# A change to a kernel

A Trainium2 kernel in raw Bass for eight cores. Each change is traced through the code before it is run; then its result is given, and at the end why.

## The inputs

From the reference program:

~~~python
kernel_name = 'mk_sandwich_d1_jaxref_2048_acc702'
def setup_inputs(seed: int = 0):
    np.random.seed(seed)
    _w = jnp.asarray
    def _L0_attn_setup():
        import jax, jax.numpy as jnp
        import numpy as np
        B, L, C, K = (4, 1024, 32, 64)
        key = jax.random.key(seed)
        k1, k2, k3, k4, k5 = jax.random.split(key, 5)
        scale = 1.0 / np.sqrt(K)
        return {'x': jax.random.normal(k1, (B, L, C * K), dtype=jnp.float32), 'Wqkv': jax.random.normal(k2, (C, K, 3 * K), dtype=jnp.float32) * scale, 'bqkv': jax.random.normal(k3, (C, 3 * K), dtype=jnp.float32) * 0.02, 'Wout': jax.random.normal(k4, (K, K), dtype=jnp.float32) * scale, 'bout': jax.random.normal(k5, (K,), dtype=jnp.float32) * 0.02}
    _L0_attn_in = _L0_attn_setup()
    def _L0_ffn_setup():
        import jax, jax.numpy as jnp
        import numpy as np
        DIM_IN = 2048
        DIM_HIDDEN = 8192
        key = jax.random.key(seed)
        k_x, k_g, k_u, k_d = jax.random.split(key, 4)
        s_in = 1.0 / np.sqrt(DIM_IN)
        s_hid = 1.0 / np.sqrt(DIM_HIDDEN)
        x = jax.random.normal(k_x, (4, 2048, DIM_IN), dtype=jnp.float32)
        w_gate = jax.random.uniform(k_g, (DIM_HIDDEN, DIM_IN), jnp.float32, -s_in, s_in)
        w_up = jax.random.uniform(k_u, (DIM_HIDDEN, DIM_IN), jnp.float32, -s_in, s_in)
        w_down = jax.random.uniform(k_d, (DIM_IN, DIM_HIDDEN), jnp.float32, -s_hid, s_hid)
        return {'x': x, 'w_gate': w_gate, 'w_up': w_up, 'w_down': w_down}
    _L0_ffn_in = _L0_ffn_setup()
    _d = {
        "L0_attn_x": _L0_attn_in["x"],
        "L0_attn_Wqkv": _L0_attn_in["Wqkv"],
        "L0_attn_bqkv": _L0_attn_in["bqkv"],
        "L0_attn_Wout": _L0_attn_in["Wout"],
        "L0_attn_bout": _L0_attn_in["bout"],
        "L0_ffn_w_gate": _L0_ffn_in["w_gate"],
        "L0_ffn_w_up": _L0_ffn_in["w_up"],
        "L0_ffn_w_down": _L0_ffn_in["w_down"],
    }
    _x0 = _d["L0_attn_x"]
    _d["L0_attn_x"] = jax.random.normal(jax.random.fold_in(jax.random.key(seed), 1), (4, 4096, 2048), dtype=_x0.dtype)
    del _x0
    return _d
~~~

## The kernel

This version passes the check below. Parts that the changes do not touch are left out, as marked.

~~~python
import numpy as np
import concourse.bass as bass
import concourse.mybir as mybir
from concourse.bass_utils import run_bass_kernel_spmd
F32 = mybir.dt.float32
BF16 = mybir.dt.bfloat16
AF = mybir.ActivationFunctionType
ALU = mybir.AluOpType
NCORES = 8
D = 2048
HID = 8192
TOK = 2048
T = 128
NC = TOK // T
W = 512
NW = TOK // W
# ... lines 17 to 23 stand in the diff
NR = 4
NCAST = 8
def atoms(g):
    s = g - FFN0
    if s < 0 or s >= 64 * NW:
        return []
    w, r = divmod(s, 64)
    return [(w, a) for a in range(3 * r // 2, 3 * (r + 1) // 2)]
def piece(a):
    if a < 32:
        return "gu", 0, a
    if a < 48:
        return "down", 0, a - 32
    if a < 80:
        return "gu", 1, a - 16
    return "down", 1, a - 80
def build_program():
    nc = bass.Bass("TRN2", target_bir_lowering=False)
    xH = nc.dram_tensor("xH", [TOK, D], F32, kind="ExternalInput").ap()
# ... lines 43 to 52 left out
    x2h = nc.dram_tensor("x2h", [TOK, D], BF16, kind="Internal").ap()
    xnh = nc.dram_tensor("xnh", [TOK, D], BF16, kind="Internal").ap()
    yT = nc.dram_tensor("yT", [D, TOK], F32, kind="ExternalOutput").ap()
    yv = yT.rearrange("(fp p) tok -> p fp tok", p=128)
    A_ = nc.alloc_sbuf_tensor
# ... lines 58 to 68 left out
    xb_sb = [A_(f"xb_sb{i}", [128, NFT * T], BF16) for i in range(NX)]
    sq_sb = A_("sq_sb", [128, NFT * T], BF16)
    xn1_sb = A_("xn1_sb", [128, NFT * T], BF16)
    es_sb = A_("es_sb", [128, NE * 4096], BF16)
    q_sb = [A_(f"q_sb{i}", [128, 16 * T], BF16) for i in range(2)]
    k_sb = [A_(f"k_sb{i}", [128, 32 * T], BF16) for i in range(2)]
    v_sb = [A_(f"v_sb{i}", [128, 16 * T], BF16) for i in range(2)]
# ... lines 76 to 79 left out
    ao_sb = A_("ao_sb", [128, NFT * T], BF16)
    a_sb = {n: A_(f"a_sb{n}", [128, T], BF16) for n in (1, 2, 3)}
    b_sb = {n: A_(f"b_sb{n}", [128, T], BF16) for n in (1, 2, 3)}
    mean_sb = A_("mean_sb", [128, T], F32)
    msq_sb = A_("msq_sb", [128, T], F32)
    var_sb = A_("var_sb", [128, T], F32)
    xn2_sb = A_("xn2_sb", [128, 4 * NFT * T], BF16)
    gated_sb = A_("gated_sb", [128, 32 * W], BF16)
    y2_sb = A_("y2_sb", [128, NFT * W], BF16)
    e1_sb = A_("e1_sb", [128, W], F32)
    m_sb = [A_(f"m_sb{i}", [128, W], BF16) for i in range(2)]
    sqw_sb = [A_(f"sqw_sb{i}", [128, W], BF16) for i in range(2)]
    x2s_sb = [A_(f"x2s_sb{i}", [128, W], BF16) for i in range(2)]
    outs_sb = A_("outs_sb", [128, W], F32)
    a4_sb = A_("a4_sb", [128, W], BF16)
    b4_sb = A_("b4_sb", [128, W], BF16)
    mean4_sb = A_("mean4_sb", [128, W], F32)
    P_ = nc.alloc_psum_tensor
    fps = [P_(f"fps{i}", [128, 512], F32) for i in range(4)]
    acc = [P_(f"acc{i}", [128, 512], F32) for i in range(2)]
    mps = [P_(f"mps{i}", [128, 512], F32) for i in range(2)]
    xn2v = xn2_sb.ap().rearrange("p (c f t) -> p c f t", c=4, f=NFT)
    aov = ao_sb.ap().rearrange("p (f t) -> p f t", f=NFT)
    def es(n):
        return es_sb.ap()[:, (n % NE) * 4096:(n % NE + 1) * 4096]
    S_ = nc.alloc_semaphore
    d_wq, d_wout, d_bias = S_("d_wq"), S_("d_wout"), S_("d_bias")
    d_x = [S_(f"d_x{i}") for i in range(NX)]
# ... lines 108 to 115 stand in the diff
    d_end = [S_(f"d_end{i}") for i in range(8)]
    p_st = {n: S_(f"p_st{n}") for n in (1, 2, 3)}
    p_qkv, p_acc, p_tile, p_st4 = S_("p_qkv"), S_("p_acc"), S_("p_tile"), S_("p_st4")
    a_sq = {n: S_(f"a_sq{n}") for n in (1, 2, 3)}
    a_rs = {n: S_(f"a_rs{n}") for n in (1, 2, 3)}
    a_qkv, a_ao, a_exp, a_rz = S_("a_qkv"), S_("a_ao"), S_("a_exp"), S_("a_rz")
    a_sig, a_y2, a_sq4, a_rs4 = S_("a_sig"), S_("a_y2"), S_("a_sq4"), S_("a_rs4")
    v_init = S_("v_init")
# ... lines 124 to 132 stand in the diff
        o = 2 * 4096 + 1024 * (dt % 8)
# ... lines 134 to 143 stand in the diff
                tensor.matmul(out=mps[bank].ap()[:, 0:T], lhsT=ones_sb.ap(),
                              rhs=src.ap()[:, ft * T:(ft + 1) * T],
                              start=(ft == 0), stop=(ft == NFT - 1), skip_group_check=True)
            tensor.wait_ge(a_sq[k], c + 1)
            for ft in range(NFT):
                mm = tensor.matmul(out=mps[bank].ap()[:, T:2 * T], lhsT=ones_sb.ap(),
                                   rhs=sq_sb.ap()[:, ft * T:(ft + 1) * T],
                                   start=(ft == 0), stop=(ft == NFT - 1), skip_group_check=True)
            mm.then_inc(p_st[k], 1)
        def in_stats(c):
            tensor.wait_ge(d_x[c % NX], x_count(c))
            if c == 0:
                tensor.wait_ge(v_init, 1)
            else:
                tensor.wait_ge(a_qkv, 8 * c)
            stats(1, c, xb_sb[c % NX], 0)
        def out_stats(c):
            tensor.wait_ge(a_ao, 4 * c + 4)
# ... lines 162 to 187 stand in the diff
                        cp, r0, r1, blk = 4 * u + i, 64 * b, 64 * b + 64, 16
                    else:
                        cp, r0, r1 = 8 * (u % 2) + 4 * b + i, 0, 128
                        blk = 0 if u < 6 else 32
                    mm = tensor.matmul(
                        out=mps[b].ap()[:, i * T:(i + 1) * T],
                        lhsT=wq_sb.ap()[r0:r1, (blk + cp) * 128:(blk + cp + 1) * 128],
                        rhs=xn1_sb.ap()[r0:r1, cp * T:(cp + 1) * T],
                        start=True, stop=True)
            mm.then_inc(p_qkv, 1)
        def accumulate(n):
            half, jj = n // 8, n % 8
            tensor.wait_ge(v_p, n + 1)
            if jj == 0:
                if n == 0:
                    tensor.wait_ge(d_wout, 16)
                else:
                    tensor.wait_ge(a_ao, 2 * half)
# ... lines 206 to 211 left out
                            lhsT=wout_sb.ap()[:, 64 * par:64 * par + 64],
                            rhs=pv[:, j, par, 8 * mh:8 * mh + 8, :],
                            start=(jj == 0 and j == 0), stop=(jj == 7 and j == 1),
                            tile_position=(0, 64 * par), skip_group_check=True)
            mm.then_inc(p_acc, 1)
        def stats4(w, dt):
            tensor.wait_ge(v_y2, 16 * w + dt + 1)
            tensor.matmul(out=fps[2].ap(), lhsT=ones_sb.ap(),
                          rhs=y2_sb.ap()[:, dt * W:(dt + 1) * W],
                          start=(dt == 0), stop=(dt == NFT - 1))
            tensor.wait_ge(a_sq4, 16 * w + dt + 1)
            tensor.matmul(out=fps[3].ap(), lhsT=ones_sb.ap(), rhs=sqw_sb[dt % 2].ap(),
                          start=(dt == 0), stop=(dt == NFT - 1)).then_inc(p_st4, 1)
        def gate_up(w, a, h):
            n = 64 * w + h
            fb = 2 * (h % 2)
            for i in range(2):
                t = 192 * w + 2 * a + i
# ... lines 230 to 237 stand in the diff
                    tensor.wait_ge(v_gated, n - 1)
                if h == 32:
                    tensor.wait_ge(a_y2, 16 * w + 15 + i)
                elif h == 0 and w > 0:
                    tensor.wait_ge(v_y2, 16 * (w - 1) + 15 + i)
                elif h == 1 and w > 0:
                    tensor.wait_ge(v_ln4, 4 * (w - 1) + 3)
                for ft in range(NFT):
                    mm = tensor.matmul(out=fps[fb + i].ap(),
                                       lhsT=ring_sb[t % NR].ap()[:, ft * 128:(ft + 1) * 128],
                                       rhs=xn2v[:, :, ft, :],
                                       start=(ft == 0), stop=(ft == NFT - 1))
                mm.then_inc(p_tile, 1)
        def down(w, a, hh, dt):
            for i in range(2):
                t = 192 * w + 2 * a + i
                tensor.wait_ge(d_ring[t % NR], 16 * (t // NR + 1))
                if i == 0:
                    if dt == 0:
                        tensor.wait_ge(v_gated, 64 * w + 32 * hh + 31)
                    elif dt >= 2 and hh == 0:
                        tensor.wait_ge(a_y2, 16 * w + dt - 1)
                    elif dt >= 2:
                        tensor.wait_ge(v_y2, 16 * w + dt - 1)
                for sh in range(16):
# ... lines 263 to 265 left out
                    mm = tensor.matmul(out=fps[dt % 2].ap(),
                                       lhsT=ring_sb[t % NR].ap()[:, sh * 128:(sh + 1) * 128],
                                       rhs=gated_sb.ap()[:, ht * W:(ht + 1) * W],
                                       start=(ht == 0), stop=(ht == 31))
                mm.then_inc(p_tile, 1)
# ... lines 271 to 273 left out
            kind, hh, i = piece(a)
            if kind == "gu":
                gate_up(w, a, i)
                if i == 0 and w > 0:
                    stats4(w - 1, 14)
                    stats4(w - 1, 15)
            else:
                down(w, a, hh, i)
        in_stats(0)
        for u in range(8):
            qkv(0, u)
        for g in range(NSTEP):
            c, k = divmod(g, 16)
            if 2 <= g < NOP + 2:
                accumulate(g - 2)
            at = atoms(g)
            if at:
                ffn(*at[0])
# ... lines 292 to 305 stand in the diff
        stats4(NW - 1, 14)
        stats4(NW - 1, 15)
    def dve_program(vector):
        vector.memset(ones_sb.ap(), 1.0).then_inc(v_init, 1)
        vector.memset(cst_sb.ap()[:, 0:1], EPS)
        vector.memset(cst_sb.ap()[:, 1:2], 1.0).then_inc(v_init, 1)
        def norm_math(k, c):
            sem, n0, bank = v_ln[k], 4 * c, 1 if k == 3 else 0
            vector.wait_ge(p_st[k], c + 1)
            vector.tensor_scalar_mul(out=mean_sb.ap(), in0=mps[bank].ap()[:, 0:T],
                                     scalar1=1.0 / D).then_inc(sem, 1)
            vector.wait_ge(sem, n0 + 1)
            vector.tensor_mul(out=msq_sb.ap(), in0=mean_sb.ap(), in1=mean_sb.ap()).then_inc(sem, 1)
            vector.wait_ge(sem, n0 + 2)
            vector.scalar_tensor_tensor(out=var_sb.ap(), in0=mps[bank].ap()[:, T:2 * T],
                                        scalar=1.0 / D, in1=msq_sb.ap(), op0=ALU.mult,
# ... lines 322 to 335 stand in the diff
            q = q_sb[c % 2].ap().rearrange("p (j t) -> p j t", j=16)[:, 2 * jj:2 * jj + 2, ts]
            k = k_sb[c % 2].ap().rearrange("p (e t) -> p e t", e=32)[:, :, ts]
            s = es(n).rearrange("p (j e t) -> p j e t", j=2, e=32)
            if n % 16 == 0:
                vector.wait_ge(a_qkv, 8 * c + 6)
            if n >= NE:
                vector.wait_ge(p_acc, n - NE + 1)
            vector.tensor_tensor(out=s, in0=q.unsqueeze(2).broadcast_to([128, 2, 32, 64]),
                                 in1=k.unsqueeze(1).broadcast_to([128, 2, 32, 64]),
                                 op=ALU.mult).then_inc(v_s, 1)
        def row_sums(n):
            e = es(n).rearrange("p (j x) -> p j x", j=2)
            z = zs_sb.ap().rearrange("p (j x) -> p j x", j=2)
            vector.wait_ge(a_exp, n + 1)
            vector.tensor_add(out=z, in0=e[:, :, 0:1024], in1=e[:, :, 1024:2048]).then_inc(v_z, 1)
            for i, ww in enumerate((512, 256, 128)):
                vector.wait_ge(v_z, 5 * n + 1 + i)
                vector.tensor_add(out=z[:, :, 0:ww], in0=z[:, :, 0:ww],
# ... lines 354 to 359 left out
        def weigh(n):
# ... lines 361 to 366 left out
            if n % 16 == 0:
                vector.wait_ge(a_qkv, 8 * c + 8)
# ... lines 369 to 374 left out
            vector.tensor_tensor(out=p, in0=p,
                                 in1=u.unsqueeze(2).broadcast_to([128, 2, 32, 64]),
                                 op=ALU.mult).then_inc(v_p, 1)
        def gated(w, h):
# ... lines 379 to 383 left out
            vector.wait_ge(p_tile, 192 * w + 2 * (h + 16 * (h // 32)) + 2)
            vector.wait_ge(v_t1, n + 1)
            if h == 32:
                vector.wait_ge(p_tile, 192 * w + 96)
            elif h == 0 and w > 0:
                vector.wait_ge(p_tile, 192 * w)
            vector.tensor_mul(out=gated_sb.ap()[:, hs * W:(hs + 1) * W],
                              in0=m_sb[pb].ap(), in1=fps[fb + 1].ap()).then_inc(v_gated, 1)
        def add_half(w, dt):
            y = y2_sb.ap()[:, dt * W:(dt + 1) * W]
            vector.wait_ge(p_tile, 192 * w + 160 + 2 * dt + 2)
            if dt == 0:
                vector.wait_ge(a_y2, 16 * w + 16)
            vector.tensor_add(out=y, in0=y, in1=fps[dt % 2].ap()).then_inc(v_y2, 1)
        def out_math(w):
            n0 = 4 * w
            vector.wait_ge(p_st4, 16 * w + 16)
            vector.tensor_scalar_mul(out=mean4_sb.ap(), in0=fps[2].ap(),
                                     scalar1=1.0 / D).then_inc(v_ln4, 1)
            vector.wait_ge(v_ln4, n0 + 1)
            vector.tensor_mul(out=e1_sb.ap(), in0=mean4_sb.ap(),
                              in1=mean4_sb.ap()).then_inc(v_ln4, 1)
            vector.wait_ge(v_ln4, n0 + 2)
            vector.scalar_tensor_tensor(out=e1_sb.ap(), in0=fps[3].ap(), scalar=1.0 / D,
                                        in1=e1_sb.ap(), op0=ALU.mult,
# ... lines 409 to 433 stand in the diff
                gated(w, i)
                if i == 0 and w > 0:
                    out_math(w - 1)
                elif i == 1 and w > 0:
                    out_shift(w - 1)
            elif hh == 1:
# ... lines 440 to 445 stand in the diff
            if k == 1 and c + 1 < NC:
# ... lines 447 to 454 stand in the diff
            if late:
                ffn(*late[0])
            if g < NOP:
                row_sums(g)
            if 1 <= g <= NOP:
                weigh(g - 1)
# ... lines 461 to 478 stand in the diff
            scalar.activation(out=sq_sb.ap(), in_=src.ap(), func=AF.Square).then_inc(a_sq[k], 1)
        def in_squares(c):
# ... lines 481 to 510 stand in the diff
            scalar.wait_ge(p_qkv, 8 * c + u + 1)
            if c == 0 and u == 0:
                scalar.wait_ge(d_bias, 64)
            if c >= 2:
                if u == 0:
                    scalar.wait_ge(v_s, 16 * (c - 1))
                elif u == 6:
                    scalar.wait_ge(v_u, 16 * (c - 1))
            for b in range(2):
                for i in range(4):
                    if u < 4:
                        e = 2 * (4 * u + i) + b
                        dst, bias, col = k_sb[c % 2], bk_sb, e
                    else:
                        cp = 8 * (u % 2) + 4 * b + i
                        dst, bias, col = (q_sb[c % 2], bq_sb, cp) if u < 6 else (v_sb[c % 2], bv_sb, cp)
                    op = scalar.activation(out=dst.ap()[:, col * T:(col + 1) * T],
                                           in_=mps[b].ap()[:, i * T:(i + 1) * T],
                                           func=AF.Identity, bias=bias.ap()[:, col:col + 1])
            op.then_inc(a_qkv, 1)
# ... lines 531 to 537 stand in the diff
                    in_=acc[mh].ap().rearrange("p (m t) -> p m t", m=8), func=AF.Identity,
                    bias=bo_sb.ap()[:, 0:1]).then_inc(a_ao, 1)
        def exps(n):
            scalar.wait_ge(v_s, n + 1)
            scalar.activation(out=es(n), in_=es(n), func=AF.Exp, scale=0.125).then_inc(a_exp, 1)
        def inv_z(n):
            scalar.wait_ge(v_z, 5 * n + 5)
            if n >= 2:
                scalar.wait_ge(v_u, n - 1)
            scalar.activation(out=rz_sb[n % 2].ap(), in_=zf_sb[n % 2].ap(),
                              func=AF.Ln).then_inc(a_rz, 1)
            scalar.wait_ge(a_rz, 2 * n + 1)
            scalar.activation(out=rz_sb[n % 2].ap(), in_=rz_sb[n % 2].ap(), func=AF.Exp,
                              scale=-1.0).then_inc(a_rz, 1)
        def sigmoid(w, h):
            n, pb, fb = 64 * w + h, h % 2, 2 * (h % 2)
            scalar.wait_ge(p_tile, 192 * w + 2 * (h + 16 * (h // 32)) + 1)
            if n >= 1:
                scalar.wait_ge(a_sig, 3 * n)
            if h == 1 and w > 0:
                scalar.wait_ge(a_rs4, 2 * w)
            scalar.activation(out=e1_sb.ap(), in_=fps[fb].ap(), func=AF.Exp,
                              scale=-1.0).then_inc(a_sig, 1)
            scalar.wait_ge(a_sig, 3 * n + 1)
            scalar.activation(out=e1_sb.ap(), in_=e1_sb.ap(), func=AF.Ln,
                              bias=1.0).then_inc(a_sig, 1)
            scalar.wait_ge(a_sig, 3 * n + 2)
            if n >= 2:
                scalar.wait_ge(v_gated, n - 1)
            scalar.activation(out=m_sb[pb].ap(), in_=e1_sb.ap(), func=AF.Exp,
                              scale=-1.0).then_inc(a_sig, 1)
# ... lines 569 to 575 stand in the diff
            scalar.wait_ge(v_y2, 16 * w + dt + 1)
            if 16 * w + dt >= 2:
                scalar.wait_ge(p_st4, 16 * w + dt - 1)
            scalar.activation(out=sqw_sb[dt % 2].ap(), in_=y2_sb.ap()[:, dt * W:(dt + 1) * W],
                              func=AF.Square).then_inc(a_sq4, 1)
        def rstd4(w):
            scalar.wait_ge(v_ln4, 4 * w + 3)
            scalar.activation(out=e1_sb.ap(), in_=e1_sb.ap(), func=AF.Ln,
# ... lines 584 to 590 stand in the diff
            kind, hh, i = piece(a)
            if kind == "gu":
                if i == 0 and w > 0:
                    out_squares4(w - 1, 15)
                sigmoid(w, i)
                if i == 0 and w > 0:
                    rstd4(w - 1)
            elif hh == 0:
                keep_half(w, i)
            elif i >= 1:
                out_squares4(w, i - 1)
        in_squares(0)
        rstd(1, 0)
        for u in range(8):
            qkv(0, u)
        exps(0)
        for g in range(NSTEP):
            c, k = divmod(g, 16)
            if k == 0 and c + 1 < NC:
                in_squares(c + 1)
            elif k == 1 and c + 1 < NC:
                rstd(1, c + 1)
            if 1 <= c <= NC:
                if k == 2:
# ... lines 615 to 626 stand in the diff
            if g < NOP:
                inv_z(g)
            if k == 1 and 1 <= c <= NC:
                attn_out(c - 1, 1)
# ... lines 631 to 639 stand in the diff
        out_squares4(NW - 1, 15)
        rstd4(NW - 1)
# ... lines 642 to 648 stand in the diff
            kind, hh, i = piece(t // 2)
            if kind == "gu":
                src = (wgT if t % 2 == 0 else wuT)[i * 128:(i + 1) * 128, :]
            else:
                r0 = ((2 * hh + t % 2) * 16 + i) * 128
                src = wdT[r0:r0 + 128, :]
            if t >= NCAST:
# ... lines 656 to 776 stand in the diff
            sync.dma_start(out=sb.ap(), in_=dr).then_inc(d_bias, 16)
        def tile(t):
            i = t % 192
            if t < 192:
                sync.wait_ge(d_cast[t % NCAST], 16 * (t // NCAST + 1))
            if t >= NR:
                sync.wait_ge(p_tile, t - NR + 1)
            sync.dma_start(out=ring_sb[t % NR].ap(),
# ... lines 785 to 803 stand in the diff
                    normed(w + 1, cl)
        sync.wait_ge(d_spill, 16 * NC)
        sync.wait_ge(p_acc, NOP)
        for i in range(4):
            c = NC - 4 + i
# ... lines 809 to 818 stand in the diff
            sync.wait_ge(d_end[i], 32)
    with nc.Block() as block:
        @block.tensor
        def _(tensor):
            pe_program(tensor)
        @block.vector
        def _(vector):
            dve_program(vector)
        @block.scalar
        def _(scalar):
            act_program(scalar)
        @block.gpsimd
        def _(gpsimd):
            pool_program(gpsimd)
        @block.sync
        def _(sync):
            sp_program(sync)
    return nc
_PROG = [None]
def _host_inputs(L0_attn_x, L0_attn_Wqkv, L0_attn_bqkv, L0_attn_Wout,
# ... lines 839 to 873 left out
    bq = np.ascontiguousarray(np.concatenate(
        [qpart[0::2].T, qpart[1::2].T], axis=0))
    bv = np.ascontiguousarray(np.concatenate(
        [vpart[0::2].T, vpart[1::2].T], axis=0))
    bk = np.ascontiguousarray(np.concatenate([kpart.T, kpart.T], axis=0))
# ... lines 879 to 881 left out
    for i in range(NCORES):
        xs = xt[i * TOK:(i + 1) * TOK]
        xHc = np.ascontiguousarray(
            xs.reshape(NC, T, NFT, 128).transpose(0, 3, 2, 1)
# ... lines 886 to 893 left out
def kernel(L0_attn_x, L0_attn_Wqkv, L0_attn_bqkv, L0_attn_Wout, L0_attn_bout,
# ... lines 895 to 901 left out
    parts = [np.asarray(r["yT"]).T for r in res.results]
    out = np.concatenate(parts, axis=0).reshape(4, 4096, D)
    return np.ascontiguousarray(out, dtype=np.float32)
~~~

## The check

Each version is built for the chip and then run in the instruction-level simulator with its race detector on. The run must end, and the outputs must be finite and agree with the reference within bounds. A version can fail by a data race, a semaphore race, a deadlock, NaN or inf, wrong values, a read of memory that it has not written, or a refusal by the build. The simulator fills memory that was never written with NaN and refuses most reads of bytes that still belong to an earlier tile. The race detector takes semaphore waits and drains, with what follows from them, as order. Queue order serves between TensorE's matmuls and transposes, except in the row-tile case below; on another engine it does not order a compute instruction's write after an earlier compute instruction's read, whatever the distance. It also counts as data races, when nothing orders them, two engines on one PSUM bank and 32-partition quadrant, reads included; two matmuls from different row tiles of one tiling mode into one bank and quadrant; and two Pool instructions in which different Q7 cores both read or both write the same 16 partitions, the cores being counted from each operand's start partition. A wait on an engine's compute instruction covers its earlier compute instructions. Most reads of SBUF or PSUM bytes last written under another tensor's name are refused, padding included.

## Change 1, to the kernel above

~~~diff
--- before.py
+++ after.py
@@ -17,7 +17,7 @@
 NFT = D // 128
 EPS = 1e-5
 NOP = 256
-FFN0 = 75
+FFN0 = 70
 NSTEP = FFN0 + 64 * NW
 NE = 4
 NX = 4
@@ -108,8 +108,8 @@
     d_cast = [S_(f"d_cast{i}") for i in range(NCAST)]
     d_ring = [S_(f"d_ring{i}") for i in range(NR)]
     d_spill = S_("d_spill")
-    d_stage = [S_(f"d_stage{i}") for i in range(4)]
-    d_xn2 = [S_(f"d_xn2{i}") for i in range(4)]
+    d_stage = [S_(f"d_stage{i}") for i in range(3)]
+    d_xn2 = [S_(f"d_xn2{i}") for i in range(3)]
     d_res = [S_(f"d_res{i}") for i in range(2)]
     d_out = S_("d_out")
     d_last = [S_(f"d_last{i}") for i in range(4)]
@@ -124,9 +124,8 @@
     v_ln = {n: S_(f"v_ln{n}") for n in (1, 2, 3)}
     v_s, v_z, v_u, v_p = S_("v_s"), S_("v_z"), S_("v_u"), S_("v_p")
     v_t1, v_gated, v_y2, v_ln4 = S_("v_t1"), S_("v_gated"), S_("v_y2"), S_("v_ln4")
-    v_fin = S_("v_fin")
-    g_xn1, g_x2, g_xn2, g_fin = S_("g_xn1"), S_("g_x2"), S_("g_xn2"), S_("g_fin")
-    g_end = S_("g_end")
+    v_xn1, v_x2, v_xn2 = S_("v_xn1"), S_("v_x2"), S_("v_xn2")
+    v_fin, v_end = S_("v_fin"), S_("v_end")
     def x_count(c):
         return 16 * (c // NX + 1)
     def end_slot(dt):
@@ -134,10 +133,8 @@
         return es_sb.ap()[:, o:o + 1024].bitcast(F32)
     def end_x2(dt):
         return es_sb.ap()[:, 0:2 * 4096].rearrange("p (c f t) -> p c f t", c=4, f=NFT)[:, :, dt, :]
-    def on_pool(dt):
-        return dt % 3 == 2
-    def end_count(dt):
-        return sum(on_pool(i) == on_pool(dt) for i in range(dt + 1))
+    def direct(c):
+        return c < 4 or c % 4 == 3
     def pe_program(tensor):
         def stats(k, c, src, bank):
             for ft in range(NFT):
@@ -162,26 +159,24 @@
             tensor.wait_ge(a_qkv, min(8 * (c + 2), 8 * NC))
             stats(3, c, ao_sb, 1)
         def res_stats(c):
-            tensor.wait_ge(g_x2, 3 * c + 3)
+            tensor.wait_ge(v_x2, 3 * c + 3)
             if c + 2 < NC:
-                tensor.wait_ge(a_qkv, 8 * (c + 2) + 1)
+                tensor.wait_ge(v_ln[1], 4 * (c + 2) + 3)
             elif c == NC - 1:
                 tensor.wait_ge(v_ln[2], 4 * (c - 1) + 3)
             stats(2, c, xb_sb[c % NX], 0)
         def qkv(c, u):
             if u == 0:
-                tensor.wait_ge(g_xn1, 2 * c + 2)
-                tensor.wait_ge(v_ln[1], 4 * c + 3)
+                tensor.wait_ge(v_xn1, 2 * c + 2)
                 if c == 0:
                     tensor.wait_ge(d_wq, 16)
                 elif c == 1:
                     tensor.wait_ge(a_qkv, 8)
                 else:
                     tensor.wait_ge(v_ln[3], 4 * (c - 2) + 3)
+                    tensor.wait_ge(v_ln[2], 4 * (c - 2) + 3)
             else:
                 tensor.wait_ge(a_qkv, 8 * c + u)
-                if u == 1 and c >= 2:
-                    tensor.wait_ge(v_ln[2], 4 * (c - 2) + 3)
             for i in range(4):
                 for b in range(2):
                     if u < 4:
@@ -230,8 +225,10 @@
                 tensor.wait_ge(d_ring[t % NR], 16 * (t // NR + 1))
                 if i == 0:
                     if h == 0:
-                        for cl in range(4):
-                            tensor.wait_ge(d_xn2[cl], 16 * (w + 1))
+                        if w > 0:
+                            for cl in range(3):
+                                tensor.wait_ge(d_xn2[cl], 16 * w)
+                        tensor.wait_ge(v_xn2, 2 * (4 * w + 4))
                     if n >= 2:
                         tensor.wait_ge(v_t1, n - 1)
                 elif n >= 2:
@@ -292,14 +289,12 @@
             if c + 1 < NC:
                 if k == 0:
                     in_stats(c + 1)
-                elif k == 5:
-                    qkv(c + 1, 0)
-                elif 8 <= k < 15:
+                elif 7 <= k < 15:
                     qkv(c + 1, k - 7)
             if 1 <= c <= NC:
                 if k == 2:
                     out_stats(c - 1)
-                elif k == 6:
+                elif k == 4:
                     res_stats(c - 1)
             if len(at) > 1:
                 ffn(*at[1])
@@ -322,14 +317,42 @@
                                         op1=ALU.subtract).then_inc(sem, 1)
         def norm_shift(k, c):
             vector.wait_ge(a_rs[k], 2 * c + 2)
-            if k == 1 and c > 0:
-                vector.wait_ge(g_xn1, 2 * c)
-            elif k == 3 and c > 0:
-                vector.wait_ge(g_x2, 3 * c)
-            elif k == 2 and c > 0:
-                vector.wait_ge(g_xn2, 2 * c)
             vector.tensor_mul(out=b_sb[k].ap(), in0=mean_sb.ap(),
                               in1=a_sb[k].ap()).then_inc(v_ln[k], 1)
+        def bc(t):
+            return t.ap().unsqueeze(1).broadcast_to([128, NFT, T])
+        def normed_in(c):
+            xb = xb_sb[c % NX].ap().rearrange("p (f t) -> p f t", f=NFT)
+            xn = xn1_sb.ap().rearrange("p (f t) -> p f t", f=NFT)
+            vector.wait_ge(d_x[c % NX], x_count(c))
+            if c >= 1:
+                vector.wait_ge(p_qkv, 8 * c)
+            vector.tensor_mul(out=xn, in0=xb, in1=bc(a_sb[1])).then_inc(v_xn1, 1)
+            vector.wait_ge(v_xn1, 2 * c + 1)
+            vector.wait_ge(v_ln[1], 4 * c + 4)
+            vector.tensor_sub(out=xn, in0=xn, in1=bc(b_sb[1])).then_inc(v_xn1, 1)
+        def residual(c):
+            xb = xb_sb[c % NX].ap().rearrange("p (f t) -> p f t", f=NFT)
+            vector.wait_ge(p_st[3], c + 1)
+            vector.tensor_mul(out=aov, in0=aov, in1=bc(a_sb[3])).then_inc(v_x2, 1)
+            vector.wait_ge(v_x2, 3 * c + 1)
+            vector.wait_ge(v_ln[3], 4 * c + 4)
+            vector.tensor_sub(out=aov, in0=aov, in1=bc(b_sb[3])).then_inc(v_x2, 1)
+            vector.wait_ge(v_x2, 3 * c + 2)
+            vector.tensor_add(out=xb, in0=xb, in1=aov).then_inc(v_x2, 1)
+        def normed_res(c):
+            xb = xb_sb[c % NX].ap().rearrange("p (f t) -> p f t", f=NFT)
+            if direct(c):
+                xn = xn2v[:, c % 4]
+                if c >= 4:
+                    vector.wait_ge(p_tile, 192 * (c // 4 - 1) + 160)
+            else:
+                xn = sq_sb.ap().rearrange("p (f t) -> p f t", f=NFT)
+                vector.wait_ge(p_st[2], c + 1)
+            vector.tensor_mul(out=xn, in0=xb, in1=bc(a_sb[2])).then_inc(v_xn2, 1)
+            vector.wait_ge(v_xn2, 2 * c + 1)
+            vector.wait_ge(v_ln[2], 4 * c + 4)
+            vector.tensor_sub(out=xn, in0=xn, in1=bc(b_sb[2])).then_inc(v_xn2, 1)
         def scores(n):
             c, half, jj = n // 16, n // 8 % 2, n % 8
             ts = slice(64 * half, 64 * half + 64)
@@ -409,25 +432,37 @@
                                         op1=ALU.subtract).then_inc(v_ln4, 1)
         def out_shift(w):
             vector.wait_ge(a_rs4, 2 * w + 2)
-            if w > 0:
-                vector.wait_ge(g_fin, 48 * w)
             vector.tensor_mul(out=b4_sb.ap(), in0=mean4_sb.ap(),
                               in1=a4_sb.ap()).then_inc(v_ln4, 1)
+        def final(w, dt):
+            n = 16 * w + dt
+            y = y2_sb.ap()[:, dt * W:(dt + 1) * W]
+            if dt == 0:
+                vector.wait_ge(v_ln4, 4 * w + 4)
+            vector.tensor_mul(out=y, in0=y, in1=a4_sb.ap()).then_inc(v_fin, 1)
+            vector.wait_ge(v_fin, 3 * n + 1)
+            vector.tensor_sub(out=y, in0=y, in1=b4_sb.ap()).then_inc(v_fin, 1)
+            vector.wait_ge(v_fin, 3 * n + 2)
+            vector.wait_ge(d_res[dt % 2], 16 * (n // 2 + 1))
+            if n >= 1:
+                vector.wait_ge(d_out, 16 * n)
+            vector.tensor_add(out=outs_sb.ap(), in0=x2s_sb[dt % 2].ap(),
+                              in1=y).then_inc(v_fin, 1)
         def last_tile(dt):
-            n0 = 3 * (end_count(dt) - 1)
             y = y2_sb.ap()[:, dt * W:(dt + 1) * W]
-            vector.tensor_mul(out=y, in0=y, in1=a4_sb.ap()).then_inc(v_fin, 1)
-            vector.wait_ge(v_fin, n0 + 1)
-            vector.tensor_sub(out=y, in0=y, in1=b4_sb.ap()).then_inc(v_fin, 1)
-            vector.wait_ge(v_fin, n0 + 2)
-            if dt < 2:
+            if dt == 0:
+                vector.wait_ge(v_ln4, 4 * NW)
                 for i in range(4):
                     vector.wait_ge(d_last[i], 16)
+            vector.tensor_mul(out=y, in0=y, in1=a4_sb.ap()).then_inc(v_end, 1)
+            vector.wait_ge(v_end, 3 * dt + 1)
+            vector.tensor_sub(out=y, in0=y, in1=b4_sb.ap()).then_inc(v_end, 1)
+            vector.wait_ge(v_end, 3 * dt + 2)
             if dt >= 8:
                 vector.wait_ge(d_end[dt % 8], 16)
             vector.tensor_add(out=end_slot(dt).rearrange("p (c t) -> p c t", c=4),
                               in0=y.rearrange("p (c t) -> p c t", c=4),
-                              in1=end_x2(dt)).then_inc(v_fin, 1)
+                              in1=end_x2(dt)).then_inc(v_end, 1)
         def ffn(w, a):
             kind, hh, i = piece(a)
             if kind == "gu":
@@ -440,6 +475,7 @@
                 add_half(w, i)
         norm_math(1, 0)
         norm_shift(1, 0)
+        normed_in(0)
         scores(0)
         for g in range(NSTEP):
             c, k = divmod(g, 16)
@@ -447,8 +483,12 @@
                 norm_math(1, c + 1)
             elif k == 3 and 1 <= c <= NC:
                 norm_math(3, c - 1)
-            elif k == 7 and 1 <= c <= NC:
+            elif k == 4 and 1 <= c <= NC:
+                residual(c - 1)
+            elif k == 5 and 1 <= c <= NC:
                 norm_math(2, c - 1)
+            elif k == 6 and 1 <= c <= NC:
+                normed_res(c - 1)
             if g + 1 < NOP:
                 scores(g + 1)
             late = atoms(g - 1)[1:]
@@ -461,18 +501,21 @@
             at = atoms(g)
             if at:
                 ffn(*at[0])
+            w, r = divmod(g - FFN0, 64)
+            if 1 <= w < NW and 4 <= r < 20:
+                final(w - 1, r - 4)
             if k == 1 and c + 1 < NC:
                 norm_shift(1, c + 1)
+                normed_in(c + 1)
             elif k == 3 and 1 <= c <= NC:
                 norm_shift(3, c - 1)
-            elif k == 7 and 1 <= c <= NC:
+            elif k == 5 and 1 <= c <= NC:
                 norm_shift(2, c - 1)
         ffn(*atoms(NSTEP - 1)[1])
         out_math(NW - 1)
         out_shift(NW - 1)
         for dt in range(NFT):
-            if not on_pool(dt):
-                last_tile(dt)
+            last_tile(dt)
     def act_program(scalar):
         scalar.wait_ge(v_init, 2)
         def squares(k, c, src):
@@ -481,30 +524,36 @@
             scalar.wait_ge(d_x[c % NX], x_count(c))
             if c >= 1:
                 scalar.wait_ge(p_st[1], c)
-            if c >= 3:
+            if c >= 3 and direct(c - 3):
                 scalar.wait_ge(p_st[2], c - 2)
+            elif c >= 3:
+                scalar.wait_ge(d_stage[(c - 3) % 4], 16 * ((c - 3) // 4))
             squares(1, c, xb_sb[c % NX])
         def out_squares(c):
             scalar.wait_ge(p_st[1], min(c + 3, NC))
-            if c >= 1:
-                scalar.wait_ge(p_st[2], c)
             scalar.wait_ge(a_ao, 4 * c + 4)
             squares(3, c, ao_sb)
         def res_squares(c):
-            scalar.wait_ge(g_x2, 3 * c + 3)
+            scalar.wait_ge(v_x2, 3 * c + 3)
+            scalar.dma_start(out=x2h[c * 128:(c + 1) * 128, :],
+                             in_=xb_sb[c % NX].ap()).then_inc(d_spill, 16)
             scalar.wait_ge(p_st[3], c + 1)
             squares(2, c, xb_sb[c % NX])
+        def stage(c):
+            scalar.wait_ge(v_xn2, 2 * c + 2)
+            scalar.dma_start(out=xnh[c * 128:(c + 1) * 128, :],
+                             in_=sq_sb.ap()).then_inc(d_stage[c % 4], 16)
         def rstd(k, c):
             scalar.wait_ge(v_ln[k], 4 * c + 3)
             scalar.activation(out=var_sb.ap(), in_=var_sb.ap(), func=AF.Ln,
                               bias=EPS).then_inc(a_rs[k], 1)
             scalar.wait_ge(a_rs[k], 2 * c + 1)
             if k == 1 and c > 0:
-                scalar.wait_ge(g_xn1, 2 * c)
+                scalar.wait_ge(v_xn1, 2 * c)
             elif k == 3 and c > 0:
-                scalar.wait_ge(g_x2, 3 * c)
+                scalar.wait_ge(v_x2, 3 * c)
             elif k == 2 and c > 0:
-                scalar.wait_ge(g_xn2, 2 * c)
+                scalar.wait_ge(v_xn2, 2 * c)
             scalar.activation(out=a_sb[k].ap(), in_=var_sb.ap(), func=AF.Exp,
                               scale=-0.5).then_inc(a_rs[k], 1)
         def qkv(c, u):
@@ -531,7 +580,7 @@
         def attn_out(c, half):
             scalar.wait_ge(p_acc, 16 * c + 8 * half + 8)
             if half == 0 and c > 0:
-                scalar.wait_ge(g_x2, 3 * c)
+                scalar.wait_ge(v_x2, 3 * c)
             for mh in range(2):
                 scalar.activation(
                     out=aov[:, 8 * mh:8 * mh + 8, 64 * half:64 * half + 64],
@@ -569,7 +618,7 @@
         def keep_half(w, dt):
             scalar.wait_ge(p_tile, 192 * w + 64 + 2 * dt + 2)
             if w > 0:
-                scalar.wait_ge(g_fin, 3 * (16 * (w - 1) + dt) + 3)
+                scalar.wait_ge(v_fin, 3 * (16 * (w - 1) + dt) + 3)
             scalar.activation(out=y2_sb.ap()[:, dt * W:(dt + 1) * W], in_=fps[dt % 2].ap(),
                               func=AF.Copy).then_inc(a_y2, 1)
         def out_squares4(w, dt):
@@ -584,7 +633,7 @@
                               bias=EPS).then_inc(a_rs4, 1)
             scalar.wait_ge(a_rs4, 2 * w + 1)
             if w > 0:
-                scalar.wait_ge(g_fin, 48 * w)
+                scalar.wait_ge(v_fin, 48 * w)
             scalar.activation(out=a4_sb.ap(), in_=e1_sb.ap(), func=AF.Exp,
                               scale=-0.5).then_inc(a_rs4, 1)
         def ffn(w, a):
@@ -615,12 +664,15 @@
                     out_squares(c - 1)
                 elif k == 3:
                     rstd(3, c - 1)
-                elif k == 6:
-                    res_squares(c - 1)
-                elif k == 7:
+                elif k == 5:
                     rstd(2, c - 1)
             if g + 1 < NOP:
                 exps(g + 1)
+            if 1 <= c <= NC:
+                if k == 4:
+                    res_squares(c - 1)
+                elif k == 6 and not direct(c - 1):
+                    stage(c - 1)
             at = atoms(g)
             if at:
                 ffn(*at[0])
@@ -631,9 +683,7 @@
             if k == 9 and c < NC:
                 attn_out(c, 0)
             if c + 1 < NC:
-                if k == 5:
-                    qkv(c + 1, 0)
-                elif 8 <= k < 15:
+                if 7 <= k < 15:
                     qkv(c + 1, k - 7)
             if len(at) > 1:
                 ffn(*at[1])
@@ -642,7 +692,8 @@
     def pool_program(gpsimd):
         def load_x(c):
             if c >= NX:
-                gpsimd.wait_ge(d_stage[c % 4], 16 * (c // 4))
+                gpsimd.wait_ge(d_spill, 16 * (c - NX + 1))
+                gpsimd.wait_ge(v_xn2, 2 * (c - NX + 1))
             gpsimd.dma_start(out=xb_sb[c % NX].ap(),
                              in_=xH[c * 128:(c + 1) * 128, :]).then_inc(d_x[c % NX], 16)
         def cast(t):
@@ -656,121 +707,38 @@
                 gpsimd.wait_ge(d_cast[t % NCAST], 16 * (t // NCAST))
             gpsimd.dma_start(out=wc[t * 128:(t + 1) * 128, :],
                              in_=src).then_inc(d_cast[t % NCAST], 16)
-        def bc(t):
-            return t.ap().unsqueeze(1).broadcast_to([128, NFT, T])
-        def normed_in(c):
-            xb = xb_sb[c % NX].ap().rearrange("p (f t) -> p f t", f=NFT)
-            xn = xn1_sb.ap().rearrange("p (f t) -> p f t", f=NFT)
-            gpsimd.wait_ge(a_rs[1], 2 * c + 2)
-            gpsimd.wait_ge(d_x[c % NX], x_count(c))
-            if c >= 1:
-                gpsimd.wait_ge(p_qkv, 8 * c)
-            gpsimd.tensor_tensor(out=xn, in0=xb, in1=bc(a_sb[1]), op=ALU.mult).then_inc(g_xn1, 1)
-            gpsimd.wait_ge(g_xn1, 2 * c + 1)
-            gpsimd.wait_ge(v_ln[1], 4 * c + 4)
-            gpsimd.tensor_tensor(out=xn, in0=xn, in1=bc(b_sb[1]),
-                                 op=ALU.subtract).then_inc(g_xn1, 1)
-        def residual(c):
-            xb = xb_sb[c % NX].ap().rearrange("p (f t) -> p f t", f=NFT)
-            gpsimd.wait_ge(a_rs[3], 2 * c + 2)
-            gpsimd.wait_ge(p_st[3], c + 1)
-            gpsimd.tensor_tensor(out=aov, in0=aov, in1=bc(a_sb[3]), op=ALU.mult).then_inc(g_x2, 1)
-            gpsimd.wait_ge(g_x2, 3 * c + 1)
-            gpsimd.wait_ge(v_ln[3], 4 * c + 4)
-            gpsimd.tensor_tensor(out=aov, in0=aov, in1=bc(b_sb[3]),
-                                 op=ALU.subtract).then_inc(g_x2, 1)
-            gpsimd.wait_ge(g_x2, 3 * c + 2)
-            gpsimd.tensor_tensor(out=xb, in0=xb, in1=aov, op=ALU.add).then_inc(g_x2, 1)
-            gpsimd.wait_ge(g_x2, 3 * c + 3)
-            gpsimd.dma_start(out=x2h[c * 128:(c + 1) * 128, :],
-                             in_=xb_sb[c % NX].ap()).then_inc(d_spill, 16)
-        def normed_res(c):
-            xb = xb_sb[c % NX].ap().rearrange("p (f t) -> p f t", f=NFT)
-            gpsimd.wait_ge(a_rs[2], 2 * c + 2)
-            gpsimd.wait_ge(p_st[2], c + 1)
-            gpsimd.wait_ge(d_spill, 16 * (c + 1))
-            gpsimd.tensor_tensor(out=xb, in0=xb, in1=bc(a_sb[2]), op=ALU.mult).then_inc(g_xn2, 1)
-            gpsimd.wait_ge(g_xn2, 2 * c + 1)
-            gpsimd.wait_ge(v_ln[2], 4 * c + 4)
-            gpsimd.tensor_tensor(out=xb, in0=xb, in1=bc(b_sb[2]),
-                                 op=ALU.subtract).then_inc(g_xn2, 1)
-            gpsimd.wait_ge(g_xn2, 2 * c + 2)
-            gpsimd.dma_start(out=xnh[c * 128:(c + 1) * 128, :],
-                             in_=xb_sb[c % NX].ap()).then_inc(d_stage[c % 4], 16)
         def fetch_res(w, dt):
             n = 16 * w + dt
             if n >= 2:
-                gpsimd.wait_ge(g_fin, 3 * (n - 2) + 3)
+                gpsimd.wait_ge(v_fin, 3 * (n - 2) + 3)
+            else:
+                gpsimd.wait_ge(d_spill, 16 * 4)
             src = x2h[w * W:(w + 1) * W, dt * 128:(dt + 1) * 128].rearrange("(c p) t -> p c t", p=128)
             gpsimd.dma_start(out=x2s_sb[dt % 2].ap().rearrange("p (c t) -> p c t", c=4),
                              in_=src).then_inc(d_res[dt % 2], 16)
-        def final(w, dt):
-            n = 16 * w + dt
-            y = y2_sb.ap()[:, dt * W:(dt + 1) * W]
-            if dt == 0:
-                gpsimd.wait_ge(v_ln4, 4 * w + 4)
-            gpsimd.tensor_tensor(out=y, in0=y, in1=a4_sb.ap(), op=ALU.mult).then_inc(g_fin, 1)
-            gpsimd.wait_ge(g_fin, 3 * n + 1)
-            gpsimd.tensor_tensor(out=y, in0=y, in1=b4_sb.ap(), op=ALU.subtract).then_inc(g_fin, 1)
-            gpsimd.wait_ge(g_fin, 3 * n + 2)
-            gpsimd.wait_ge(d_res[dt % 2], 16 * (n // 2 + 1))
-            if n >= 1:
-                gpsimd.wait_ge(d_out, 16 * n)
-            gpsimd.tensor_tensor(out=outs_sb.ap(), in0=x2s_sb[dt % 2].ap(), in1=y,
-                                 op=ALU.add).then_inc(g_fin, 1)
-            gpsimd.wait_ge(g_fin, 3 * n + 3)
+        def write_out(w, dt):
+            gpsimd.wait_ge(v_fin, 3 * (16 * w + dt) + 3)
             gpsimd.dma_start(out=yv[:, dt:dt + 1, w * W:(w + 1) * W],
                              in_=outs_sb.ap().unsqueeze(1)).then_inc(d_out, 16)
-        def last_tile(dt):
-            n0 = 3 * (end_count(dt) - 1)
-            y = y2_sb.ap()[:, dt * W:(dt + 1) * W]
-            if n0 == 0:
-                gpsimd.wait_ge(v_ln4, 4 * NW)
-                for i in range(4):
-                    gpsimd.wait_ge(d_last[i], 16)
-            gpsimd.tensor_tensor(out=y, in0=y, in1=a4_sb.ap(), op=ALU.mult).then_inc(g_end, 1)
-            gpsimd.wait_ge(g_end, n0 + 1)
-            gpsimd.tensor_tensor(out=y, in0=y, in1=b4_sb.ap(), op=ALU.subtract).then_inc(g_end, 1)
-            gpsimd.wait_ge(g_end, n0 + 2)
-            if dt >= 8:
-                gpsimd.wait_ge(d_end[dt % 8], 16)
-            gpsimd.tensor_tensor(out=end_slot(dt).rearrange("p (c t) -> p c t", c=4),
-                                 in0=y.rearrange("p (c t) -> p c t", c=4), in1=end_x2(dt),
-                                 op=ALU.add).then_inc(g_end, 1)
         load_x(0)
         gpsimd.dma_start(out=wq_sb.ap(), in_=wqkv_d).then_inc(d_wq, 16)
         load_x(1)
         gpsimd.dma_start(out=wout_sb.ap(), in_=wout_d).then_inc(d_wout, 16)
-        load_x(2)
-        load_x(3)
-        normed_in(0)
-        done = 8
-        for t in range(done):
+        x_after = {8: 2, 20: 3, 52: 4, 88: 5, 120: 6, 152: 7, 180: 8}
+        for t in range(192):
             cast(t)
-        for g in range(NSTEP):
-            c, k = divmod(g, 16)
-            if k == 2 and c + 1 < NC:
-                normed_in(c + 1)
-            if 1 <= c <= NC:
-                if k == 4:
-                    residual(c - 1)
-                elif k == 8:
-                    normed_res(c - 1)
-                elif k == 10 and c + 3 < NC:
-                    load_x(c + 3)
-            for _ in range(1 if g < FFN0 else 2):
-                if done < 192:
-                    cast(done)
-                    done += 1
-            w, r = divmod(g - FFN0, 64)
-            if 1 <= w < NW:
-                if 4 <= r < 20:
-                    final(w - 1, r - 4)
-                if 2 <= r < 18:
-                    fetch_res(w - 1, r - 2)
-        for dt in range(NFT):
-            if on_pool(dt):
-                last_tile(dt)
+            if t in x_after:
+                load_x(x_after[t])
+        for w in range(1, NW):
+            for c in range(4 * w + 5, min(4 * w + 7, NC)):
+                load_x(c)
+            fetch_res(w - 1, 0)
+            for dt in range(NFT):
+                if dt + 1 < NFT:
+                    fetch_res(w - 1, dt + 1)
+                write_out(w - 1, dt)
+            for c in range(4 * w + 7, min(4 * w + 9, NC)):
+                load_x(c)
         gpsimd.wait_ge(d_out, 16 * 16 * (NW - 1))
     def sp_program(sync):
         for sb, dr in ((bq_sb, bq_d), (bk_sb, bk_d), (bv_sb, bv_d), (bo_sb, bo_d)):
@@ -785,19 +753,14 @@
                            in_=wc[i * 128:(i + 1) * 128, :]).then_inc(d_ring[t % NR], 16)
         def normed(w, cl):
             c = 4 * w + cl
-            if w > 0:
-                sync.wait_ge(p_tile, 192 * (w - 1) + 160)
-            sync.wait_ge(d_stage[cl], 16 * (w + 1))
+            sync.wait_ge(p_tile, 192 * (w - 1) + 160)
+            sync.wait_ge(d_stage[cl], 16 * w)
             sync.dma_start(out=xn2_sb.ap()[:, cl * 2048:(cl + 1) * 2048],
                            in_=xnh[c * 128:(c + 1) * 128, :]).then_inc(d_xn2[cl], 16)
         for t in range(NR):
             tile(t)
-        for cl in range(4):
-            normed(0, cl)
         for t in range(NR, 192 * NW):
             w, i = divmod(t, 192)
-            if i == 0:
-                normed(w, 3)
             tile(t)
             if i == 160 + NR and w + 1 < NW:
                 for cl in range(3):
@@ -809,10 +772,7 @@
             sync.dma_start(out=es_sb.ap()[:, i * 2048:(i + 1) * 2048],
                            in_=x2h[c * 128:(c + 1) * 128, :]).then_inc(d_last[i], 16)
         for dt in range(NFT):
-            if on_pool(dt):
-                sync.wait_ge(g_end, 3 * end_count(dt))
-            else:
-                sync.wait_ge(v_fin, 3 * end_count(dt))
+            sync.wait_ge(v_end, 3 * dt + 3)
             sync.dma_start(out=yv[:, dt:dt + 1, (NW - 1) * W:NW * W],
                            in_=end_slot(dt).unsqueeze(1)).then_inc(d_end[dt % 8], 16)
         for i in range(8):
~~~

### Trace

1. The hunks, in order.
   - `FFN0` goes 75→70, so NSTEP = 326.
   - `d_stage` and `d_xn2` shrink to 3 entries.
   - The `g_*` semaphores become `v_xn1, v_x2, v_xn2, v_fin, v_end`; `direct(c)` is new.
   - PE: `res_stats`, `qkv` and `gate_up` waits change. qkv moves to k=7..14, res_stats to k=4.
   - DVE gains `normed_in`, `residual`, `normed_res`, `final` and every `last_tile`.
   - ACT: `in_squares` and `out_squares` waits change; `res_squares` and `stage` now issue DMAs.
   - Pool keeps only loads, casts, `fetch_res` and `write_out`.
   - SP: `normed` runs only for w≥1, cl 0..2.

2. Does an index overrun the 3-entry lists? `in_squares` uses `d_stage[(c - 3) % 4]` only when `direct(c-3)` is false, so (c-3)%4 is 0..2. `stage(c)` runs only for non-direct c. `normed` uses cl in range(3), as does the PE wait. No index reaches 3.

3. Stage counts. For c=4, `stage` brings d_stage[0] to 16; `normed(1,0)` waits 16·1. `in_squares(7)` waits d_stage[0] ≥ 16·(4//4)=16. For c=8, the waits are 32. One DMA is in flight per semaphore, since stage(8) follows in_squares(8) and later steps; stage(4) was awaited by in_squares(7). The counts agree.

4. sq_sb: writers are ACT squares and DVE `normed_res` (non-direct). At c=4, normed_res sits at g=16·5+6. It waits p_st[2] ≥ 5, after PE read the squares. The next writer is in_squares(7), run at c'=6, k=0, since `in_squares(c + 1)` has c=6, g=96. But normed_res(4) is at g=86 and between them nothing writes sq_sb: out_squares(5) is at g=98, after in_squares(7). in_squares(7) waits the stage DMA of 4. For c=5: normed_res at g=102, in_squares(8) at 112 waits d_stage[1]. c=14: normed_res at 16·15+6; in_squares(17) does not exist, and out_squares(15) comes at g=258 and writes sq_sb. Its waits are p_st[1] ≥ 16, a_ao ≥ 64, with no wait on d_stage[2].

5. Is that closed otherwise? stage(14) is a DMA reading sq_sb, issued at g=246 by ACT. out_squares(15) at g=258 writes sq_sb. Orders that could carry d_stage[2]=48: SP `normed(3, 2)` waits it, then adds d_xn2; PE waits d_xn2 at h=0 of w=3. FFN step for w=3 starts at g=70+192=262, after 258. in_squares is run for c+1<NC, so the last is in_squares(15) at g=224, waiting d_stage for c=12. The same question for c=13: normed_res(13) at g=16·14+6=230, stage(13) at 230, then out_squares(14) at g=242 writes sq_sb. in_squares(16) does not exist, so the wait on d_stage[1] for 13 is missing too.

6. Does anything else order stage(13)'s DMA before out_squares(14)? ACT at g=242 waits p_st[1] ≥ min(17,16) and a_ao. Neither depends on d_stage. Pool `load_x` waits d_spill and v_xn2, not d_stage. `normed(3,1)` on SP waits d_stage[1] ≥ 48; SP issues it at tile i=164 of w=2, and what follows on SP is ring tiles 549 and up. PE waits d_ring for those tiles. Tile t is consumed at the step: tile t=192·2+165=549 is piece a=82, r=54 or 55 (atoms 3r/2: r=54→81, r=55→82,83). Step g=70+128+55=253. So the PE wait following normed(3,·) first bites at g=253, after 242.

7. Range check on that: does the guard `if i == 160 + NR` run after `tile(t)`, i=164, so normed comes after tile 548 and waits p_tile ≥ 192·2+160=544? p_tile 544 is atom 80 done, in the r=53 step, g=251. So SP cannot even reach the d_stage[1] wait before g≈251. Thus out_squares(14) at g=242 precedes any observer of stage(13)'s completion.

8. For 14: out_squares(15) is at g=258. SP's normed(3,2) precedes tile 549, which PE waits at g=253; p_tile then is awaited by ACT sigmoid/DVE before 258. So that case is closed. The gap is only c=13.

9. Earlier out_squares positions: stage(9) at g=166, next sq_sb write in_squares(12) at g=176 waits it. out_squares(10) at 178 follows. For c=12: stage at g=214, in_squares(15) at 224 waits d_stage[0] ≥ 48. Only 13 lacks a following in_squares.

10. Also at g=242..246: out_squares(14) then res_squares(14) at 244, and normed_res(14) by DVE, all write sq_sb without the wait. The Trainium skill (DMA: Bandwidth & Descriptors) makes the completion semaphore the ordering for a DMA, so the reader of sq_sb and the Square activation have no edge. Twelve steps lie between, yet elapsed time is no order for the detector.

11. xb_sb hazards. `residual` writes xb_sb after v_x2; the x2h spill reads it; load_x waits d_spill and v_xn2. ACT res_squares reads xb: load_x(c) needs v_xn2 2(c-3), or 2(c-NX+1); normed_res follows rstd(2), which follows PE stats over the squares. d_spill counts several DMAs, but spill c follows steps apart; load_x(c) waits 16·(c-3) with spill c-3 unissued until residual c-3. Could spill c-3 complete its share while c-4 is unfinished? load_x for the former awaits d_spill only on Pool, so two spills can be in flight on one semaphore; 16·(c-3) counts all issued up to c-4 with c-3 possibly adding. With NX=4, load_x(4) waits 16: spill 0, and spill 1 may add partial increments if Pool is late. This is a second possible weakness, though it is the same shape as the earlier `d_spill` style, where `normed_res` waited `16 * (c + 1)` each chunk; that block is now gone.

12. Deadlock check. PE qkv(c+1,0) at k=7 waits v_xn1 from normed_in at k=1 and v_ln[2] of c-1 chunk from k=5 norm_math: both earlier. res_stats at k=4 waits v_x2 from residual k=4, which needs p_st[3] from k=2. ACT rstd(2) at k=5 follows DVE norm_math(2) at k=5. Direct chunk 7 waits p_tile ≥ 160 at g=134; atom 79 ends near r=53, g=123, earlier. Chunk 11 at g=198 needs 352, at g=187. Chunk 15 at g=262 needs 544, g=251. x loads: load_x(4) waits v_xn2 2 after cast 52, fed by g=22; no cycle shows.

13. Forecast: two faults are visible by reading. The d_spill shared count would appear as a semaphore race if the detector meets overlapping spills; load_x(5) waits 32 while spill 2 may be issued. Waiters that saw earlier spills do not gate ACT, which issues them. However load_x(c+4) feeds in_squares(c+4), holding spills to within about three of one another, so overlap is not excluded by any wait. Chunk 1's spill at g=36 is issued without any d_spill wait on ACT, so the `16` wait can be met by mixed increments. That comes early, at g=36, ahead of the sq_sb overwrite at g=242. Whether the detector counts DMAs issued from one queue as such a race is not stated by the Trainium skill; the sq_sb overwrite is a plain unordered write after a DMA read on every schedule, and ranks first in certainty. A data race is the forecast.

Verdict before the run: it fails with a data race (chance of passing: 12 in 100).

### Result

The version failed with a semaphore race.

~~~text
SemaphoreRace: Activation (I-26955) increments semaphore 119:d_spill from 16 to 32 and is not ordered after Pool (I-32462)'s wait for it >= 16, which can be met by Activation (I-26737) (incremented it to 16) and also by this update: on hardware the wait may pass after either.
~~~

## Trying a fix

Step 11 found it: update 16 to 32 of `d_spill` is spill 1 from `res_squares(1)` (I-26955), Pool's wait (I-32462) is `load_x(4)`, and I-26737 is spill 0. Ordering each spill on ACT serves every waiter. Step 5's `stage(13)` gap is mended in `out_squares`.

~~~diff
--- before.py
+++ after.py
@@ -532,8 +532,12 @@
         def out_squares(c):
             scalar.wait_ge(p_st[1], min(c + 3, NC))
+            if c >= 1 and not direct(c - 1):
+                scalar.wait_ge(d_stage[(c - 1) % 4], 16 * ((c - 1) // 4))
             scalar.wait_ge(a_ao, 4 * c + 4)
             squares(3, c, ao_sb)
         def res_squares(c):
             scalar.wait_ge(v_x2, 3 * c + 3)
+            if c >= 1:
+                scalar.wait_ge(d_spill, 16 * c)
             scalar.dma_start(out=x2h[c * 128:(c + 1) * 128, :],
                              in_=xb_sb[c % NX].ap()).then_inc(d_spill, 16)
~~~

Spill c is now issued after all 16·c earlier counts, so its increment follows those that any smaller wait counted. The added stage wait reaches 48 for chunk 13, issued at step 230 and awaited at 242. Both waits name DMAs that ACT issued earlier, so neither should deadlock. A further hidden fault in the large move from Pool to DVE is the remaining risk. Chance of passing: 85 in 100.

The patched version passed the check.

The run confirms the patched version under the check, not on a chip, where it was not run. It cures the fault by a real order: ACT holds each spill until the one before has landed, which gives up any overlap between spills. The wait in `out_squares` adds new order only for chunks 14 and 15, and step 8 had already closed 15. No message named that gap and no run tested the hunk alone, so it is not proven.

## Why change 1 failed

A wait for a count is safe against a later increment if that increment is ordered after the wait, or after the increments that the wait counted. In the kernel before the change, Pool issued each spill itself, and `normed_res` waited `16 * (c + 1)` there before the next.

The Trainium skill's page on DMA says that two DMAs in flight on one semaphore can meet a count together before the first has landed. A chip could then refill `xb_sb[0]` while spill 0 still reads it; the 16-step gap makes that rare.

The trace in hindsight. Steps 11 and 13 reached the cause, but step 13 ranked it second: "the sq_sb overwrite is a plain unordered write after a DMA read on every schedule, and ranks first in certainty". It left open whether the detector objects, though the check lists "a semaphore race" among the failures. Spill 1 against Pool's wait is equally unordered, and stands at g=36 against g=242 for the overwrite, so it had to come first.

Step 11 also called it "the same shape as the earlier `d_spill` style", although the removed wait it quotes ordered each spill.

Step 7 says p_tile 544 is "atom 80 done"; it ends atom 79, and `tile(548)` itself waits 545. The step g=251 stands.

Step 8 names ACT's `sigmoid`, but the atoms at g=253 are down pieces: DVE's `add_half` waits p_tile there and ACT follows through `out_squares4`. The case of chunk 14 is closed all the same. Step 9's "Only 13 lacks a following in_squares" overlooks chunk 14, which lacks one too and is closed only by step 8.

The `sq_sb` fault of steps 5 to 10 agrees with the printed lines for chunk 13, but the message does not report it. The patched version lacks it: `out_squares(14)` waits `d_stage[1]` at 48.

To carry over. When DMA issue moves to another engine while the waiter stays behind, check that each increment of a shared semaphore is ordered after the waits for lower counts, or after the increments those waits counted. Among faults equally unordered, forecast the one met earliest in the run.
